# A change to a kernel

A Trainium2 kernel in raw Bass. Each change is traced through the code before it is run; then its result is given, and at the end why.

## The kernel

This version passes the check below. Parts that the changes do not touch are left out, as marked.

~~~python
from contextlib import ExitStack
import numpy as np
import concourse.bass as bass
from concourse import mybir
F32 = mybir.dt.float32
BF16 = mybir.dt.bfloat16
I32 = mybir.dt.int32
U32 = mybir.dt.uint32
ALU = mybir.AluOpType
ACT = mybir.ActivationFunctionType
AX = mybir.AxisListType
P = 128
SELU_ALPHA = 1.6732632423543772
SELU_SCALE = 1.0507009873554805
EPS = 1e-5
TWO_ONES = float(np.array([0x3F803F80], np.uint32).view(np.float32)[0])
# ... lines 17 to 23 stand in the diff
    NB = BINS1 - 1
    HD = D // H
    T = B * L // P
    F = g_wi.shape[1]
    FC = F // P
    E = e_wi.shape[0]
    NG = 4
    TG = T // NG
    GTOK = TG * P
    BG = GTOK // L
# ... lines 34 to 41 stand in the diff
    NC = T * CAND // P
    XWW = 3 * D + 4 * E
    MAXRI = T * CAND // CAP
    assert (L, D, NB, HD, P // CAND, CAP) == (64, P, 32, 8, TG, P)
    st = ExitStack()
    with st:
        def dram(name, shape, dt):
            return nc.dram_tensor(name, shape, dt, kind="Internal").ap()
        def sb(name, shape, dt, where=st):
# ... lines 51 to 57 stand in the diff
        ident_bf = sb("ident_bf", [P, P], BF16)
        lower = sb("lower", [P, P], BF16)
# ... lines 60 to 70 left out
        w_ei = sb("w_ei", [P, E, F], F32)
        w_eo = sb("w_eo", [P, E, FC, D], F32)
# ... lines 73 to 81 left out
        shift = sb("shift", [P, T], F32)
        lnalpha = sb("lnalpha", [P, 1], F32)
# ... lines 84 to 103 stand in the diff
        bin_f = sb("bin_f", [P, 1], F32, ab)
        bin_id = sb("bin_id", [P, 1], F32, ab)
        part_i = sb("part_i", [P, 2], I32, ab)
        jmask = sb("jmask", [P, JB], F32, ab)
        tab = sb("tab", [P, H], F32, ab)
        tab_last = sb("tab_last", [P, H], F32, ab)
# ... lines 110 to 120 left out
        posk = wf[:, 0:T * L * 3].rearrange("p (t k c) -> p t k c", t=T, c=3)
        df = wf2[:, 0:T * L * 3].rearrange("p (t k c) -> p t k c", t=T, c=3)
        d2 = wf[:, T * L * 3:T * L * 4].rearrange("p (t k) -> p t k", t=T)
        rt, sm, near = df[:, :, :, 0], df[:, :, :, 1], df[:, :, :, 2]
        dv = wf2[:, T * L * 3:T * L * 4].rearrange("p (t k) -> p t k", t=T)
        binv = sb("binv", [P, T, L], BF16, ab)
# ... lines 127 to 164 left out
        pair = [st.enter_context(nc.psum_tensor(f"pair{i}", [P, 1024], F32)) for i in range(4)]
        bank = [pair[i // 2][:, 512 * (i % 2):512 * (i % 2) + 512] for i in range(8)]
        SPS = [bank[0], bank[1], bank[2], bank[3]]
        PTP = [bank[4], bank[5]]
        OPS, MPS = bank[6], bank[7]
        YB = [OPS, MPS, PTP[1], OPS]
        NY = len(YB)
        SCB = [PTP[0], SPS[0]]
# ... lines 173 to 194 stand in the diff
            "hr_done", "y_mm", "yb_done", "y3_done", "sc_mm", "xw_done", "eb_mm", "eb_row"))
        mem_mm, mem_ev, y0_done, yr_done, gt1_ev, eo_scaled, g1_zero, vs_done = map(sem, (
            "mem_mm", "mem_ev", "y0_done", "yr_done", "gt1_ev", "eo_scaled", "g1_zero", "vs_done"))
        w3_done, f_done, gb_mm, gb_ready, back_mm, rsum_done, stats_done, rstd_done = map(sem, (
# ... lines 199 to 219 stand in the diff
                n[0] += 1
                ins.then_inc(s, 1)
                eng.wait_ge(s, first + n[0])
# ... lines 223 to 226 left out
        col = lambda v: v.rearrange("(p a) -> p a", a=1)
# ... lines 228 to 233 stand in the diff
            def load_x(g):
                sp.dma_start(X[:, tiles(g), :], xt_dram[:, tiles(g), :]).then_inc(d_x[g], 16)
            def load_cx(g):
                sp.dma_start(CX[:, tiles(g), :], cx_dram[:, tiles(g), :]).then_inc(d_cx[g], 16)
            def load_pos(g):
                for b2 in range(2):
                    src = pos.rearrange("(t b) k c -> b t (k c)", b=2)[b2:b2 + 1, tiles(g)]
                    sp.dma_start(posk[b2 * L:(b2 + 1) * L, tiles(g)].rearrange("p t k c -> p t (k c)"),
                                 src.broadcast_to([L, TG, L * 3])).then_inc(d_pos[g], 16)
            def store_bins(g):
                sp.wait_ge(bins_done, g + 1)
                for b2 in range(2):
                    sp.dma_start(bins_dram[tiles(g), :, :, b2, :].rearrange("t j i m -> (j i) t m"), binv[b2 * L:(b2 + 1) * L, tiles(g), :]
                                 ).then_inc(d_binw[g], 16)
            def spread_bins(t):
                if t % TG == 0:
                    sp.wait_ge(d_binw[t // TG], 32)
                if t >= 4:
# ... lines 252 to 329 stand in the diff
                    sp.dma_start(gbi[:, :], g_bi.rearrange("(c p) -> p c", p=P), allow_slow_non_contiguous=True).then_inc(d_gate, 16)
                    sp.dma_start(gbo_b[:, :], row(g_bo).broadcast_to([P, D])).then_inc(d_gate, 16)
# ... lines 332 to 340 stand in the diff
                sp.wait_ge(x_back[g], outer)
                sp.dma_start(out_dram[:, tiles(g), :], X[:, tiles(g), :]).then_inc(d_out, 16)
            sp.wait_ge(d_out, 16 * NG)
        @block.gpsimd
# ... lines 345 to 352 stand in the diff
                pool.wait_ge(xn_done, g + 1)
                nc.gpsimd.tensor_tensor(X[:, tiles(g), :], X[:, tiles(g), :], bo_b[:, :].unsqueeze(1).broadcast_to([P, TG, D]), ALU.add).then_inc(xb_done, 1)
            def differences(g):
                ts = tiles(g)
                pool.wait_ge(d_pos[g], 32)
                nc.gpsimd.tensor_tensor(df[:, ts], posq[:, ts, :].unsqueeze(2).broadcast_to([P, TG, L, 3]), posk[:, ts], ALU.subtract).then_inc(df_done[1], 1)
            def distances(g):
                ts = tiles(g)
# ... lines 361 to 371 stand in the diff
            def last2(g):
                pool.wait_ge(x2r_done, g + 1)
                pool.wait_ge(p1_done, g + 1)
                nc.gpsimd.tensor_tensor(XW[:, tiles(g), 2 * D:3 * D], x2r[:, :, :], XW[:, tiles(g), D:2 * D], ALU.subtract).then_inc(xw_done, 1)
                pool.wait_ge(xw_done, g + 1)
            nc.gpsimd.memset(lnalpha[:, :], float(np.log(SELU_ALPHA))).then_inc(pool_const, 1)
            pool.wait_ge(pool_const, WARM)
            link(nc.gpsimd.memset(half_neg[:, :], -0.5))
            link(nc.gpsimd.memset(ident[:, :], 0.0))
            nc.gpsimd.affine_select(out=ident[:, :], in_=ident[:, :], compare_op=ALU.not_equal, fill=1.0,
                                    base=0, pattern=[[-1, P]], channel_multiplier=1).then_inc(pool_const, 1)
# ... lines 383 to 412 stand in the diff
            link(nc.gpsimd.memset(ones_row[:, :], 1.0))
            link(nc.gpsimd.memset(lower[:, :], 1.0))
            nc.gpsimd.affine_select(out=lower[:, :], in_=lower[:, :], compare_op=ALU.is_gt, fill=0.0,
# ... lines 416 to 439 left out
            link(nc.gpsimd.tensor_tensor(Wr[:, :, :], Wt[:, :, :], w3[0], ALU.subtract))
            link(nc.gpsimd.tensor_copy(w3[1], Wr[:, :, :]))
            nc.gpsimd.tensor_tensor(w3[2], Wr[:, :, :], w3[1], ALU.subtract).then_inc(w3_done, 1)
        @block.scalar
# ... lines 444 to 455 stand in the diff
                act.wait_ge(ct_tr, g + 1)
                if g >= 2:
                    act.wait_ge(k_mm, g - 1)
# ... lines 459 to 469 stand in the diff
                    q = slice(h2 * L, (h2 + 1) * L)
                    nc.scalar.activation(VD[q, BG * g:BG * (g + 1), :, h2 * HD:(h2 + 1) * HD],
                                         (OPS, MPS)[g % 2][q, :].rearrange("p (b c d) -> p b c d", b=BG, c=HP), ACT.Copy).then_inc(v_ev, 1)
            def evac_xt(g):
                act.wait_ge(xt_tr, g + 1)
# ... lines 475 to 534 stand in the diff
            def norm2(g):
                act.wait_ge(shift_done, g + 1)
                for t in range(TG * g, TG * g + TG):
                    last = nc.scalar.activation(XN2[:, t, :], X[:, t, :], ACT.Identity, scale=rstd[:, t:t + 1], bias=shift[:, t:t + 1])
                last.then_inc(n2_done, 1)
            def first_part(g):
                act.wait_ge(n2_done, g + 1)
# ... lines 542 to 626 left out
        def _(dve):
            link, _n = chain(dve, dve_c)
            def statistics(g):
                dve.wait_ge(d_x[g], 16)
                for t in range(TG * g, TG * g + TG):
                    last = nc.vector.bn_stats(stats[:, t, :], X[:, t, :])
                link(last)
                for t in range(TG * g, TG * g + TG):
                    last = nc.vector.bn_aggr(mv[:, t, :], stats[:, t, :])
                link(last)
                nc.vector.tensor_scalar(vare[:, tiles(g)], mv[:, tiles(g), 1], EPS, None, ALU.add).then_inc(stats_ready, 1)
            def normalise(g):
                dve.wait_ge(rstd_done, g + 1)
                if g >= 2:
                    dve.wait_ge(xt_tr, g - 1)
# ... lines 642 to 676 stand in the diff
                    dve.wait_ge(s_mm, t - 1)
                nc.vector.tensor_scalar(OH[:, t % 2, :], BB[:, t % 4, :], bin_id[:, 0:1], None, ALU.is_equal).then_inc(oh_done, 1)
            def after_attention(r, t):
                if r is not None:
                    dve.wait_ge(wo_mm, r + 1)
                    nc.vector.tensor_tensor(X[:, r, :], X[:, r, :], MPS[:, P:2 * P], ALU.add).then_inc(x2_done, 1)
# ... lines 683 to 689 left out
                if t is not None:
# ... lines 691 to 693 left out
                    nc.vector.tensor_tensor(AO[:, t % 2, :].rearrange("p (c h d) -> p c h d", c=HP, h=2),
                                            o[:, :, 0:2 * HD].rearrange("p c (h d) -> p c h d", h=2),
                                            rsum[:, :].rearrange("p (c h) -> p c h", h=2).unsqueeze(3).broadcast_to([P, HP, 2, HD]),
                                            ALU.mult).then_inc(ao_done, 1)
                if r is not None:
                    dve.wait_ge(stats_done, r + 1)
                    nc.vector.bn_aggr(mv[:, r, :], stats[:, r, :]).then_inc(mv2_done, 1)
                    if r % TG == TG - 1:
                        dve.wait_ge(mv2_done, r + 1)
# ... lines 703 to 760 stand in the diff
                dve.wait_ge(s_mm, t + 1)
                rows = pair[t % 2][:, :].rearrange("p (i h k) -> p h i k", i=2, h=H)
                link(nc.vector.reduce_max(mx[:, t % 2], rows, AX.XY))
                if t >= 2:
                    dve.wait_ge(p_tr, 2 * (t - 1))
                nc.vector.tensor_tensor(PR[:, t % 2].rearrange("p h (i k) -> p h i k", i=2), rows,
                                        mx[:, t % 2].unsqueeze(2).unsqueeze(3).broadcast_to([P, H, 2, L // 2]), ALU.subtract).then_inc(sub_done, 1)
# ... lines 768 to 796 left out
            def choose():
                ts = slice(0, T)
# ... lines 799 to 843 left out
            ts = slice(0, T)
# ... lines 845 to 941 left out
        def _(pe):
            mm, tr = nc.tensor.matmul, nc.tensor.transpose
            def ctx_transposes(g):
                pe.wait_ge(d_cx[g], 16)
                if g >= 2:
                    pe.wait_ge(xt_ev, g - 1)
                for u in range(TG):
                    last = tr(PTP[g % 2][:, u * P:(u + 1) * P], CX[:, TG * g + u, :], ident[:, :])
                last.then_inc(ct_tr, 1)
# ... lines 951 to 959 stand in the diff
                for b in range(BG):
                    for h2 in range(2):
                        last = mm((OPS, MPS)[g % 2][h2 * L:(h2 + 1) * L, b * L:(b + 1) * L],
                                  CT[:, g % 2, b * L:(b + 1) * L], wv[:, h2], start=True, stop=True)
                last.then_inc(v_mm, 1)
            def x_transposes(g):
                pe.wait_ge(xn_done, g + 1)
                pe.wait_ge(ct_ev, g + 1)
                for u in range(TG):
                    last = tr(PTP[g % 2][:, u * P:(u + 1) * P], XN[:, g % 2, u, :], ident[:, :])
                last.then_inc(xt_tr, 1)
# ... lines 971 to 1007 stand in the diff
                for i in range(IB):
                    ih, i8_ = i // 8, i % 8
# ... lines 1010 to 1029 stand in the diff
                    if t >= 1:
                        pe.wait_ge(pt_ev, 2 * (t - 1) + half + 1)
                    else:
                        pe.wait_ge(xt_ev, NG)
# ... lines 1034 to 1049 left out
            def ao_transpose(t):
                pe.wait_ge(ao_done, t + 1)
                if t >= 1:
                    pe.wait_ge(x2_done, t)
                tr(MPS[:, 0:P], AO[:, t % 2, :], ident[:, :]).then_inc(ao_tr, 1)
# ... lines 1055 to 1067 stand in the diff
                    pe.wait_ge(n2_ev, g - 1)
                else:
                    pe.wait_ge(pt_ev, 2 * (T - 1 + g) - 1 + g)
                for u in range(TG):
                    last = tr(PTP[g % 2][:, u * P:(u + 1) * P], XN2[:, TG * g + u, :], ident[:, :])
# ... lines 1073 to 1084 left out
            for t in range(T):
# ... lines 1086 to 1088 left out
                p_transposes(t)
                if t >= 1:
# ... lines 1091 to 1105 stand in the diff
                last.then_inc(gb_mm, 1)
            def expert_corrections():
# ... lines 1108 to 1154 left out
            with pe.Fori(0, outer) as ro:
# ... lines 1156 to 1160 left out
                def places():
# ... lines 1162 to 1165 left out
                    mm(MPS[:, 0:NC * E].rearrange("p (q e) -> p q e", e=E), lower[:, :], memc[:, :, :], start=False, stop=True,
                       skip_group_check=True).then_inc(slot_mm, 1)
# ... lines 1168 to 1278 left out
~~~

## The check

Each version is built for the chip and then run in the instruction-level simulator with its race detector on. The run must end, and the outputs must be finite and agree with the reference within bounds. A version can fail by a data race, a semaphore race, a deadlock, NaN or inf, wrong values, a read of memory that it has not written, or a refusal by the build. The simulator fills memory that was never written with NaN and refuses most reads of bytes that still belong to an earlier tile. The race detector takes semaphore waits and drains, with what follows from them, as order. Queue order serves between TensorE's matmuls and transposes, except in the row-tile case below; on another engine it does not order a compute instruction's write after an earlier compute instruction's read, whatever the distance. It also counts as data races, when nothing orders them, two engines on one PSUM bank and 32-partition quadrant, reads included; two matmuls from different row tiles of one tiling mode into one bank and quadrant; and two Pool instructions in which different Q7 cores both read or both write the same 16 partitions, the cores being counted from each operand's start partition. A wait on an engine's compute instruction covers its earlier compute instructions. Most reads of SBUF or PSUM bytes last written under another tensor's name are refused, padding included.

## Change 1, to the kernel above

~~~diff
--- before.py
+++ after.py
@@ -17,7 +17,6 @@
 MAX_DIST = 5.0
 CAND = 32
 CAP = 128
-PRODUCTS = [(0, 0), (0, 1), (0, 2), (1, 0), (1, 1), (2, 0)]
 def build(nc, x, ctx_in, pos, Wq, bq, Wk, bk, Wv, bv, Wo, bo, emb, g_wi, g_bi, g_wo, g_bo, e_wi, e_bi, e_wo, e_bo, out):
     B, L, D = x.shape
     BINS1, H = emb.shape
@@ -34,8 +33,10 @@
     JB = P // NB
     IB = L // JB
     HP = H // 2
-    NPR = len(PRODUCTS)
-    KR = 2 * NPR * HD
+    JH = 8
+    KBUF = 3
+    RG = H // JH
+    RP = JH * HD
     VW = 2 * HD + 2
     SC = HD ** -0.5
     SLOTS = E * CAP
@@ -51,7 +52,6 @@
             return where.enter_context(nc.sbuf_tensor(name, shape, dt))
         def sem(name):
             return st.enter_context(nc.semaphore(name))
-        part_dram = {s: dram(f"part_dram_{s}", [P, n, B * L], BF16) for s, n in (("q", 3), ("k", 3))}
         bins_dram = dram("bins_dram", [T, JB, IB, 2, L], BF16)
         X = sb("X", [P, T, D], F32)
         ident = sb("ident", [P, P], F32)
@@ -84,20 +84,21 @@
         junk = sb("junk", [P, 1], F32)
         ab = ExitStack()
         posq = sb("posq", [P, T, 3], F32, ab)
+        posT = sb("posT", [T, P * 3], F32, ab)
         CX = XN2
         early = XW[:, :, :].rearrange("p t w -> p (t w)").bitcast(F32)
         XCT = early[:, 0:4 * GTOK].rearrange("p (a n) -> p a n", a=4)
         XN = early[:, 4 * GTOK:6 * GTOK].rearrange("p (a t d) -> p a t d", a=2, t=TG)
         XT, CT = XCT[:, 0:2, :], XCT[:, 2:4, :]
         w_q = sb("w_q", [P, D], F32, ab)
+        w_k = sb("w_k", [P, D], F32, ab)
         w_att = sb("w_att", [P, 4, D], F32, ab)
+        brow = sb("brow", [1, 5, D], F32, ab)
         bcols = sb("bcols", [P, 4], F32, ab)
         bo_b = sb("bo_b", [P, D], F32, ab)
-        KS = sb("KS", [KR, 2, HP, 2, GTOK], BF16, ab)
-        QS = sb("QS", [KR, 2, HP, GTOK], BF16, ab)
-        rest = sb("rest", [P, GTOK], F32, ab)
-        PBUF = {"q": 3, "k": 2}
-        parts = {s: sb(f"parts_{s}", [P, PBUF[s], 3, GTOK], BF16, ab) for s in "qk"}
+        KT = sb("KT", [P, 2, GTOK], F32, ab)
+        KD = sb("KD", [P, KBUF, JH, GTOK], F32, ab)
+        QT = sb("QT", [P, NG, GTOK], F32, ab)
         VD = sb("VD", [P, B, HP, VW], F32, ab)
         BB = sb("BB", [P, 4, IB * P], BF16, ab)
         OH = sb("OH", [P, 2, IB * P], BF16, ab)
@@ -173,22 +174,22 @@
         BKB = [SPS[1], SPS[2], SPS[3], SPS[0]]
         LGB = [PTP[0], PTP[1], MPS, SPS[0]]
         KQB = {"k": [SPS[0], SPS[1]], "q": [SPS[2], SPS[3]]}
-        d_posq, oh_done, q_parts, k_parts, q_mid, s_mm, pool_c, d_out = map(sem, (
-            "d_posq", "oh_done", "q_parts", "k_parts", "q_mid", "s_mm", "pool_c", "d_out"))
+        d_posq, oh_done, posq_tr, posq_done, bias_tr, perm_done, s_first, s_mm, pool_c, d_out = map(sem, (
+            "d_posq", "oh_done", "posq_tr", "posq_done", "bias_tr", "perm_done", "s_first", "s_mm", "pool_c", "d_out"))
         stats_ready, d_small, xn_done, xb_done, d_wk, d_wv, d_wq, d_tab = map(sem, (
             "stats_ready", "d_small", "xn_done", "xb_done", "d_wk", "d_wv", "d_wq", "d_tab"))
-        ct_tr, k_mm, v_mm, ct_ev, k_hi, v_ev, xt_tr, q_mm = map(sem, (
-            "ct_tr", "k_mm", "v_mm", "ct_ev", "k_hi", "v_ev", "xt_tr", "q_mm"))
-        xt_ev, q_hi, ge_done, d_gate, d_eb, d_ew, ao_tr, wo_mm = map(sem, (
-            "xt_ev", "q_hi", "ge_done", "d_gate", "d_eb", "d_ew", "ao_tr", "wo_mm"))
+        ct_tr, k_mm, v_mm, ct_ev, k_ev, v_ev, xt_tr, q_mm = map(sem, (
+            "ct_tr", "k_mm", "v_mm", "ct_ev", "k_ev", "v_ev", "xt_tr", "q_mm"))
+        xt_ev, q_ev, ge_done, d_gate, d_eb, d_ew, ao_tr, wo_mm = map(sem, (
+            "xt_ev", "q_ev", "ge_done", "d_gate", "d_eb", "d_ew", "ao_tr", "wo_mm"))
         aot_ev, sub_done, exp_done, pv_mm, p_tr, pt_ev, n2_tr, n2_ev = map(sem, (
             "aot_ev", "sub_done", "exp_done", "pv_mm", "p_tr", "pt_ev", "n2_tr", "n2_ev"))
         consts2, h_mm, sg_done, cnt_done, xc_mm, xc_ev, g1_tr, xg_mm = map(sem, (
             "consts2", "h_mm", "sg_done", "cnt_done", "xc_mm", "xc_ev", "g1_tr", "xg_mm"))
-        xg_ev, g2_tr, gt2_ev, eh_mm, se_done, he_done, dve_c, k_r = map(sem, (
-            "xg_ev", "g2_tr", "gt2_ev", "eh_mm", "se_done", "he_done", "dve_c", "k_r"))
-        q_r, x2_done, mv2_done, n2_done, ao_done, lg_mm, lg_ev, rank_mm = map(sem, (
-            "q_r", "x2_done", "mv2_done", "n2_done", "ao_done", "lg_mm", "lg_ev", "rank_mm"))
+        xg_ev, g2_tr, gt2_ev, eh_mm, se_done, he_done, dve_c = map(sem, (
+            "xg_ev", "g2_tr", "gt2_ev", "eh_mm", "se_done", "he_done", "dve_c"))
+        x2_done, mv2_done, n2_done, ao_done, lg_mm, lg_ev, rank_mm = map(sem, (
+            "x2_done", "mv2_done", "n2_done", "ao_done", "lg_mm", "lg_ev", "rank_mm"))
         cnt_half, dve_outer, g1_done, slot_mm, dve_inner, g2_done, ws_mm, wsl_done = map(sem, (
             "cnt_half", "dve_outer", "g1_done", "slot_mm", "dve_inner", "g2_done", "ws_mm", "wsl_done"))
         hr_done, y_mm, yb_done, y3_done, sc_mm, xw_done, eb_mm, eb_row = map(sem, (
@@ -199,21 +200,18 @@
             "w3_done", "f_done", "gb_mm", "gb_ready", "back_mm", "rsum_done", "stats_done", "rstd_done"))
         var2_done, shift_done, p0_done, p1_done, x2r_done, pool_const, dve_const, d_late = map(sem, (
             "var2_done", "shift_done", "p0_done", "p1_done", "x2r_done", "pool_const", "dve_const", "d_late"))
-        WARM, IDENT, PART, KEYS0, KEYS1, VD_ONES, CONSTS = range(1, 8)
-        VD_ZERO, JMASK, BIN_ID, BQ_SCALED, BD_READY, WQ_SCALED = 1, 2, 3, 4, 4 + JB, 5 + JB
+        WARM, IDENT, PART, KEYS, VD_ONES, CONSTS = 1, 2, 3, 4, 4 + KBUF, 5 + KBUF
+        VD_ZERO, BIASES, WQ_SCALED, BD_READY = 1, 2, 3, 3 + JB
         oc3_done = [sem(f"oc3_done{half}") for half in range(2)]
-        sq_done, root_done, rt_done, edge_done, bins_done = map(sem, ("sq_done", "root_done", "rt_done", "edge_done", "bins_done"))
-        df_done, d2_clamped, near_done = ([sem(f"{name}_{who}") for who in ("dve", "pool")] for name in ("df_done", "d2_clamped", "near_done"))
+        sq_done, root_done, bins_done = map(sem, ("sq_done", "root_done", "bins_done"))
+        df_done, d2_done = ([sem(f"{name}_{who}") for who in ("dve", "pool")] for name in ("df_done", "d2_done"))
         by_maker = lambda sems, g: (sems[0], 1) if g == 0 else (sems[1], g)
         d_pos, d_binw = ([sem(f"{name}{g}") for g in range(NG)] for name in ("d_pos", "d_binw"))
         d_cx = [sem(f"d_cx{g}") for g in range(NG)]
         d_x = [sem(f"d_x{g}") for g in range(NG)]
         x_back = [sem(f"x_back{q}") for q in range(NC)]
         d_bb = [sem(f"d_bb{i}") for i in range(4)]
-        d_part = {s: [sem(f"d_{s}part{i}") for i in range(PBUF[s])] for s in "qk"}
-        d_stack = {s: [sem(f"d_{s}stack{i}") for i in range(2)] for s in "qk"}
-        STORES = {"k": 1, "q": 3}
-        STACKS = {"k": 2 * NPR, "q": NPR}
+        d_kd = [sem(f"d_kd{g}") for g in range(NG)]
         def chain(eng, s, first=0):
             n = [0]
             def link(ins):
@@ -228,6 +226,8 @@
         pos_dram = pos.rearrange("b l c -> (b l) c").rearrange("(t p) c -> p t c", p=P)
         row = lambda v: v.rearrange("(a n) -> a n", a=1)
         tiles = lambda g: slice(TG * g, TG * (g + 1))
+        by_head = lambda a: a.rearrange("p (r j d) -> p r j d", r=RG, j=JH)
+        by_turns = lambda a: a.rearrange("p (r d j) -> p r j d", r=RG, j=JH)
         block = st.enter_context(nc.Block())
         @block.sync
         def _(sp):
@@ -252,78 +252,48 @@
                     sp.wait_ge(oh_done, t - 3)
                 sp.dma_start(BB[:, t % 4, :], bins_dram[t].rearrange("j i b m -> j (i b m)").unsqueeze(0).broadcast_to([NB, JB, IB * P])
                              ).then_inc(d_bb[t % 4], 16)
-            def store_keys(g):
-                sp.wait_ge(k_parts, g + 1)
-                now = slice(GTOK * g, GTOK * (g + 1))
-                sp.dma_start(part_dram["k"][:, :, now], parts["k"][:, g % PBUF["k"]]).then_inc(d_part["k"][g % PBUF["k"]], 16)
-            def store_query_part(g, i):
-                sp.wait_ge((q_hi, q_mid, q_parts)[i], g + 1)
-                now = slice(GTOK * g, GTOK * (g + 1))
-                sp.dma_start(part_dram["q"][:, i, now], parts["q"][:, g % PBUF["q"], i, :]).then_inc(d_part["q"][g % PBUF["q"]], 16)
-            def stack_keys(g):
-                sp.wait_ge(d_part["k"][g % PBUF["k"]], 16 * STORES["k"] * (g // PBUF["k"] + 1))
-                if g >= 2:
-                    sp.wait_ge(s_mm, TG * (g - 1))
+            def spread_keys(g):
+                sp.wait_ge(k_ev, g + 1)
+                if g < KBUF:
+                    sp.wait_ge(pool_const, KEYS + g)
                 else:
-                    sp.wait_ge(pool_const, KEYS0 + g)
-                now = slice(GTOK * g, GTOK * (g + 1))
-                for h2 in range(2):
-                    for n in range(NPR):
-                        sp.dma_start(KS[h2 * KR // 2 + n:(h2 + 1) * KR // 2:NPR, g % 2, :, h2, :],
-                                     part_dram["k"][:, PRODUCTS[n][1], now].rearrange("(c h d) t -> h d c t", h=2, d=HD)[h2]
-                                     ).then_inc(d_stack["k"][g % 2], 16)
-            def stack_queries(g):
-                sp.wait_ge(d_part["q"][g % PBUF["q"]], 16 * STORES["q"] * (g // PBUF["q"] + 1))
-                if g >= 2:
-                    sp.wait_ge(s_mm, TG * (g - 1))
-                now = slice(GTOK * g, GTOK * (g + 1))
-                for n in range(NPR):
-                    sp.dma_start(QS[n:KR:NPR, g % 2], part_dram["q"][:, PRODUCTS[n][0], now].rearrange("(c r) t -> r c t", c=HP)
-                                 ).then_inc(d_stack["q"][g % 2], 16)
+                    sp.wait_ge(s_mm, TG * (g - KBUF + 1))
+                for j in range(JH):
+                    sp.dma_start(KD[j::JH, g % KBUF, j, :], KT[j::JH, g % 2, :]).then_inc(d_kd[g], 16)
+            def load_expert(e):
+                sp.dma_start(w_ei[:, e, :], e_wi[e]).then_inc(d_ew, 16)
+                sp.dma_start(w_eo[:, e, :, :], e_wo[e].rearrange("(c p) h -> p c h", p=P)).then_inc(d_ew, 16)
+            sp.dma_start(posT[:, :], pos.rearrange("b l c -> (b l c)").rearrange("(t n) -> t n", t=T)).then_inc(d_posq, 16)
+            load_pos(0)
             load_x(0)
-            load_pos(0)
-            sp.dma_start(posq[:, :, :], pos_dram).then_inc(d_posq, 16)
             load_cx(1)
             load_x(1)
             load_cx(2)
             load_x(2)
+            load_pos(1)
             load_cx(3)
             load_x(3)
-            sp.dma_start(bcols[:, 2:3], col(bv)).then_inc(d_late, 16)
+            load_pos(2)
+            load_pos(3)
             sp.dma_start(w_att[:, 3, :], Wo).then_inc(d_late, 16)
             sp.dma_start(bo_b[:, :], row(bo).broadcast_to([P, D])).then_inc(d_late, 16)
-            load_pos(1)
-            load_pos(2)
-            store_keys(0)
-            store_query_part(0, 0)
+            spread_keys(0)
             store_bins(0)
-            stack_keys(0)
-            store_query_part(0, 1)
-            store_query_part(0, 2)
             spread_bins(0)
-            load_pos(3)
-            stack_queries(0)
             spread_bins(1)
-            store_keys(1)
-            for i in range(3):
-                store_query_part(1, i)
+            spread_keys(1)
             spread_bins(2)
-            stack_keys(1)
-            stack_queries(1)
-            store_keys(2)
+            spread_keys(2)
             spread_bins(3)
-            store_keys(3)
-            for g in range(2, NG):
-                for i in range(3):
-                    store_query_part(g, i)
             store_bins(1)
             for t in range(4, T):
                 spread_bins(t)
                 if t in (5, 7):
                     store_bins(2 + t // 7)
-                if t in (2 * TG - 1, 3 * TG - 1):
-                    stack_keys((t + 1) // TG)
-                    stack_queries((t + 1) // TG)
+                if t == 2 * TG - 1:
+                    spread_keys(NG - 1)
+                if t >= T - E:
+                    load_expert(t - (T - E))
                 if t == TG + 2:
                     sp.dma_start(w_gi[:, :], g_wi).then_inc(d_gate, 16)
                     sp.dma_start(w_go[:, :, :], g_wo.rearrange("(c p) h -> p c h", p=P)).then_inc(d_gate, 16)
@@ -332,9 +302,6 @@
                 if t == 2 * TG + 1:
                     sp.dma_start(ebi[:, :, :], e_bi.rearrange("e (c p) -> p e c", p=P), allow_slow_non_contiguous=True).then_inc(d_eb, 16)
                     sp.dma_start(ebo_rows[1:2, :, :], e_bo.rearrange("(a e) h -> a e h", a=1)).then_inc(d_eb, 16)
-            for e in range(E):
-                sp.dma_start(w_ei[:, e, :], e_wi[e]).then_inc(d_ew, 16)
-                sp.dma_start(w_eo[:, e, :, :], e_wo[e].rearrange("(c p) h -> p c h", p=P)).then_inc(d_ew, 16)
             sp.wait_ge(cnt_done, 1)
             outer = sp.value_load(cnt_i[0:1, 0:1], min_val=1, max_val=P // CAND)
             for g in range(NG):
@@ -345,8 +312,8 @@
         def _(pool):
             link, _n = chain(pool, pool_c)
             def zero_keys(a):
-                nc.gpsimd.memset(KS[:, a].rearrange("p c h n -> p (c h n)").bitcast(F32), 0.0).then_inc(pool_const, 1)
-                pool.wait_ge(pool_const, KEYS0 + a)
+                nc.gpsimd.memset(KD[:, a].rearrange("p j n -> p (j n)"), 0.0).then_inc(pool_const, 1)
+                pool.wait_ge(pool_const, KEYS + a)
             def inverse_std(g):
                 nc.gpsimd.tensor_tensor(rstd[:, tiles(g)], vare[:, tiles(g)], half_neg[:, :], ALU.pow).then_inc(rstd_done, 1)
             def add_bo(g):
@@ -361,11 +328,7 @@
                 pool.wait_ge(sq_done, g + 1)
                 link(nc.gpsimd.tensor_tensor(d2[:, ts], df[:, ts, :, 0], df[:, ts, :, 1], ALU.add))
                 link(nc.gpsimd.tensor_tensor(d2[:, ts], d2[:, ts], df[:, ts, :, 2], ALU.add))
-                nc.gpsimd.tensor_scalar(d2[:, ts], d2[:, ts], 1e-30, 1e30, ALU.max, ALU.min).then_inc(d2_clamped[1], 1)
-            def edges(g):
-                ts = tiles(g)
-                pool.wait_ge(edge_done, g + 1)
-                nc.gpsimd.tensor_tensor(near[:, ts], sm[:, ts], d2[:, ts], ALU.subtract).then_inc(near_done[1], 1)
+                nc.gpsimd.tensor_scalar(d2[:, ts], d2[:, ts], 1e-30, 1e30, ALU.max, ALU.min).then_inc(d2_done[1], 1)
             def rest2(g):
                 pool.wait_ge(p0_done, g + 1)
                 nc.gpsimd.tensor_tensor(x2r[:, :, :], XN2[:, tiles(g), :], XW[:, tiles(g), 0:D], ALU.subtract).then_inc(x2r_done, 1)
@@ -383,30 +346,28 @@
             pool.wait_ge(pool_const, IDENT)
             nc.gpsimd.iota(part_i[:, 0:1], [[0, 1]], base=0, channel_multiplier=1).then_inc(pool_const, 1)
             pool.wait_ge(pool_const, PART)
-            zero_keys(0)
-            zero_keys(1)
+            for a in range(KBUF):
+                zero_keys(a)
             pool.wait_ge(dve_const, VD_ZERO)
             link(nc.gpsimd.memset(VD[0:L, :, :, 2 * HD:2 * HD + 1], 1.0))
             nc.gpsimd.memset(VD[L:P, :, :, 2 * HD + 1:VW], 1.0).then_inc(pool_const, 1)
             pool.wait_ge(pool_const, VD_ONES)
-            for g in range(2):
-                pool.wait_ge(stats_ready, g + 1)
-                inverse_std(g)
-            pool.wait_ge(d_posq, 16)
+            pool.wait_ge(stats_ready, 1)
+            inverse_std(0)
+            pool.wait_ge(posq_done, 1)
             differences(1)
+            pool.wait_ge(stats_ready, 2)
+            inverse_std(1)
+            distances(1)
             pool.wait_ge(stats_ready, 3)
             inverse_std(2)
-            distances(1)
             differences(2)
             pool.wait_ge(stats_ready, 4)
             inverse_std(3)
             distances(2)
             differences(3)
-            edges(1)
             distances(3)
-            edges(2)
-            edges(3)
-            pool.wait_ge(d_late, 48)
+            pool.wait_ge(d_late, 32)
             for g in range(NG):
                 add_bo(g)
             nc.gpsimd.memset(neg_alpha[:, :], -SELU_ALPHA)
@@ -444,12 +405,12 @@
         def _(act):
             act.dma_start(CX[:, tiles(0), :], cx_dram[:, tiles(0), :]).then_inc(d_cx[0], 16)
             act.dma_start(w_att[:, 1, :], Wk).then_inc(d_wk, 16)
+            act.dma_start(w_att[:, 0, :], Wq).then_inc(d_wq, 16)
+            for i, v in enumerate((bq, bk, bv)):
+                act.dma_start(brow[:, i, :], row(v)).then_inc(d_small, 16)
+            act.dma_start(w_att[:, 2, :], Wv).then_inc(d_wv, 16)
             act.dma_start(tab[:, :], emb[0:NB, :].unsqueeze(1).broadcast_to([NB, JB, H])).then_inc(d_tab, 16)
             act.dma_start(tab_last[:, :], emb[NB:NB + 1, :].broadcast_to([P, H])).then_inc(d_tab, 16)
-            act.dma_start(w_att[:, 0, :], Wq).then_inc(d_wq, 16)
-            for i, v in enumerate((bq, bk)):
-                act.dma_start(bcols[:, i:i + 1], col(v)).then_inc(d_small, 16)
-            act.dma_start(w_att[:, 2, :], Wv).then_inc(d_wv, 16)
             act.wait_ge(pool_const, WARM)
             nc.scalar.activation(junk[:, :], lnalpha[:, :], ACT.Sqrt)
             def evac_ct(g):
@@ -459,11 +420,11 @@
                     act.wait_ge(v_mm, g - 1)
                 nc.scalar.activation(CT[:, g % 2, :].rearrange("p (b i j) -> p b i j", b=BG, j=JB),
                                      PTP[g % 2][:, :].rearrange("p (b j i) -> p b i j", b=BG, j=JB), ACT.Copy).then_inc(ct_ev, 1)
-            def k_first(g):
+            def evac_k(g):
                 act.wait_ge(k_mm, g + 1)
-                if g >= PBUF["k"]:
-                    act.wait_ge(d_part["k"][g % PBUF["k"]], 16 * STORES["k"] * (g // PBUF["k"]))
-                nc.scalar.activation(parts["k"][:, g % PBUF["k"], 0, :], KQB["k"][g % 2][:, :], ACT.Identity, bias=bcols[:, 1:2]).then_inc(k_hi, 1)
+                if g >= 2:
+                    act.wait_ge(d_kd[g - 2], 16 * JH)
+                nc.scalar.activation(KT[:, g % 2, :], KQB["k"][g % 2][:, :], ACT.Identity, bias=bcols[:, 1:2]).then_inc(k_ev, 1)
             def values(g):
                 act.wait_ge(v_mm, g + 1)
                 for h2 in range(2):
@@ -475,60 +436,56 @@
                 if g >= 2:
                     act.wait_ge(q_mm, g - 1)
                 nc.scalar.activation(XT[:, g % 2, :], PTP[g % 2][:, :], ACT.Copy).then_inc(xt_ev, 1)
-            def q_first(g):
+            def evac_q(g):
                 act.wait_ge(q_mm, g + 1)
-                if g >= PBUF["q"]:
-                    act.wait_ge(d_part["q"][g % PBUF["q"]], 16 * STORES["q"] * (g // PBUF["q"]))
-                nc.scalar.activation(parts["q"][:, g % PBUF["q"], 0, :], KQB["q"][g % 2][:, :], ACT.Identity, bias=bcols[:, 3:4]).then_inc(q_hi, 1)
+                nc.scalar.activation(QT[:, g, :], KQB["q"][g % 2][:, :], ACT.Identity, bias=bcols[:, 3:4]).then_inc(q_ev, 1)
             def square(g):
                 act.wait_ge(*by_maker(df_done, g))
                 nc.scalar.activation(df[:, tiles(g)], df[:, tiles(g)], ACT.Square).then_inc(sq_done, 1)
             def root(g):
-                act.wait_ge(*by_maker(d2_clamped, g))
+                act.wait_ge(*by_maker(d2_done, g))
                 nc.scalar.activation(dv[:, tiles(g)], d2[:, tiles(g)], ACT.Sqrt).then_inc(root_done, 1)
-            def edge(g):
-                act.wait_ge(rt_done, g + 1)
-                nc.scalar.activation(sm[:, tiles(g)], rt[:, tiles(g)], ACT.Square, scale=MAX_DIST / NB).then_inc(edge_done, 1)
+            act.wait_ge(d_wk, 16)
+            nc.scalar.activation(by_turns(w_k[:, :]), by_head(w_att[:, 1, :]), ACT.Copy).then_inc(perm_done, 1)
+            act.wait_ge(d_small, 48)
+            for i in range(2):
+                last = nc.scalar.activation(by_turns(brow[:, 3 + i, :]), by_head(brow[:, i, :]), ACT.Copy)
+            last.then_inc(perm_done, 1)
             evac_ct(0)
             square(0)
-            act.wait_ge(d_small, 32)
-            k_first(0)
+            act.wait_ge(dve_const, BIASES)
+            evac_k(0)
             root(0)
             evac_ct(1)
-            edge(0)
             evac_xt(0)
             act.wait_ge(pool_const, VD_ONES)
             values(0)
-            act.wait_ge(dve_const, BQ_SCALED)
-            q_first(0)
-            k_first(1)
+            evac_k(1)
+            evac_q(0)
+            square(1)
+            evac_ct(2)
             evac_xt(1)
-            square(1)
             values(1)
-            q_first(1)
-            evac_ct(2)
-            k_first(2)
+            evac_k(2)
+            evac_q(1)
             root(1)
-            square(2)
             evac_ct(3)
             evac_xt(2)
-            edge(1)
+            square(2)
             values(2)
-            k_first(3)
+            evac_k(3)
+            evac_q(2)
+            evac_xt(3)
             root(2)
-            q_first(2)
-            evac_xt(3)
-            edge(2)
+            values(3)
+            evac_q(3)
             square(3)
-            values(3)
-            q_first(3)
             root(3)
-            edge(3)
             nc.scalar.activation(junk[:, :], lnalpha[:, :], ACT.Exp)
             def aot(t):
                 act.wait_ge(ao_tr, t + 1)
                 if t == 0:
-                    act.wait_ge(d_late, 48)
+                    act.wait_ge(d_late, 32)
                 if t >= 2:
                     act.wait_ge(wo_mm, t - 1)
                 nc.scalar.activation(AOT[:, t % 2, :], MPS[:, 0:P], ACT.Identity, bias=bcols[:, 2:3]).then_inc(aot_ev, 1)
@@ -642,35 +599,17 @@
                 for t in range(TG * g, TG * g + TG):
                     last = nc.vector.tensor_scalar(XN[:, g % 2, t % TG, :], X[:, t, :], mv[:, t, 0:1], rstd[:, t:t + 1], ALU.subtract, ALU.mult)
                 last.then_inc(xn_done, 1)
-            def nearest(g):
+            def negative_bins(g):
                 ts = tiles(g)
                 dve.wait_ge(root_done, g + 1)
                 link(nc.vector.tensor_scalar(dv[:, ts], dv[:, ts], NB / MAX_DIST, 2.0 ** 23, ALU.mult, ALU.add))
-                nc.vector.tensor_scalar(rt[:, ts], dv[:, ts], -2.0 ** 23, None, ALU.add).then_inc(rt_done, 1)
-            def negative_bins(g):
-                ts = tiles(g)
-                if g == 0:
-                    dve.wait_ge(edge_done, g + 1)
-                    nc.vector.tensor_tensor(near[:, ts], sm[:, ts], d2[:, ts], ALU.subtract).then_inc(near_done[0], 1)
-                dve.wait_ge(*by_maker(near_done, g))
-                nc.vector.scalar_tensor_tensor(out=binv[:, ts, :], in0=near[:, ts], scalar=0.0, in1=rt[:, ts], op0=ALU.is_gt, op1=ALU.subtract).then_inc(bins_done, 1)
+                link(nc.vector.tensor_scalar(rt[:, ts], dv[:, ts], -2.0 ** 23, None, ALU.add))
+                link(nc.vector.scalar_tensor_tensor(out=sm[:, ts], in0=rt[:, ts], scalar=(MAX_DIST / NB) ** 2, in1=rt[:, ts], op0=ALU.mult, op1=ALU.mult))
+                link(nc.vector.tensor_tensor(near[:, ts], sm[:, ts], d2[:, ts], ALU.is_gt))
+                nc.vector.tensor_tensor(binv[:, ts, :], near[:, ts], rt[:, ts], ALU.subtract).then_inc(bins_done, 1)
             def shifts2(g):
                 dve.wait_ge(rstd_done, NG + g + 1)
                 nc.vector.scalar_tensor_tensor(out=shift[:, tiles(g)], in0=mv[:, tiles(g), 0], scalar=-1.0, in1=rstd[:, tiles(g)], op0=ALU.mult, op1=ALU.mult).then_inc(shift_done, 1)
-            def split(s, g):
-                hi, bias, done_r, done = ((k_hi, bcols[:, 1:2], k_r, k_parts), (q_hi, bcols[:, 3:4], q_r, q_parts))[s == "q"]
-                dve.wait_ge(hi, g + 1)
-                p3 = parts[s][:, g % PBUF[s]]
-                nc.vector.scalar_tensor_tensor(out=rest[:, :], in0=KQB[s][g % 2][:, :], scalar=bias, in1=p3[:, 0, :],
-                                               op0=ALU.add, op1=ALU.subtract).then_inc(done_r, 1)
-                dve.wait_ge(done_r, g + 1)
-                if s == "q":
-                    nc.vector.tensor_copy(p3[:, 1, :], rest[:, :]).then_inc(q_mid, 1)
-                    dve.wait_ge(q_mid, g + 1)
-                else:
-                    link(nc.vector.tensor_copy(p3[:, 1, :], rest[:, :]))
-                nc.vector.tensor_tensor(p3[:, 2, :], rest[:, :], p3[:, 1, :], ALU.subtract).then_inc(done, 1)
-                dve.wait_ge(done, g + 1)
             def one_hot(t):
                 dve.wait_ge(d_bb[t % 4], 16 * (t // 4 + 1))
                 if t >= 2:
@@ -703,58 +642,48 @@
                         g = r // TG
                         nc.vector.tensor_scalar(vare[:, tiles(g)], mv[:, tiles(g), 1], EPS, None, ALU.add).then_inc(var2_done, 1)
             nc.vector.memset(VD[:, :, :, :], 0.0).then_inc(dve_const, 1)
+            first = tiles(0)
+            dve.wait_ge(posq_tr, 1)
+            nc.vector.tensor_copy(posq[:, :, :], MPS[:, 0:3 * T].rearrange("p (c t) -> p t c", c=3)).then_inc(posq_done, 1)
+            dve.wait_ge(posq_done, 1)
+            dve.wait_ge(d_pos[0], 32)
+            nc.vector.tensor_tensor(df[:, first], posq[:, first, :].unsqueeze(2).broadcast_to([P, TG, L, 3]), posk[:, first], ALU.subtract).then_inc(df_done[0], 1)
+            dve.wait_ge(bias_tr, 1)
+            link(nc.vector.tensor_copy(bcols[:, 1:3], OPS[:, 1:3]))
+            nc.vector.tensor_scalar(bcols[:, 3:4], OPS[:, 0:1], SC, None, ALU.mult).then_inc(dve_const, 1)
+            statistics(0)
+            dve.wait_ge(sq_done, 1)
+            link(nc.vector.tensor_tensor(d2[:, first], df[:, first, :, 0], df[:, first, :, 1], ALU.add))
+            link(nc.vector.tensor_tensor(d2[:, first], d2[:, first], df[:, first, :, 2], ALU.add))
+            nc.vector.tensor_scalar(d2[:, first], d2[:, first], 1e-30, 1e30, ALU.max, ALU.min).then_inc(d2_done[0], 1)
+            dve.wait_ge(d_wq, 16)
+            nc.vector.tensor_scalar(by_turns(w_q[:, :]), by_head(w_att[:, 0, :]), SC, None, ALU.mult).then_inc(dve_const, 1)
+            normalise(0)
+            negative_bins(0)
+            statistics(1)
             dve.wait_ge(pool_const, IDENT)
-            nc.vector.reduce_sum(jmask[:, :], ident[:, :].rearrange("p (b j) -> p j b", j=JB), AX.X).then_inc(dve_const, 1)
+            link(nc.vector.reduce_sum(jmask[:, :], ident[:, :].rearrange("p (b j) -> p j b", j=JB), AX.X))
             dve.wait_ge(pool_const, PART)
             link(nc.vector.tensor_scalar(part_i[:, 1:2], part_i[:, 0:1], JB.bit_length() - 1, None, ALU.logical_shift_right))
             link(nc.vector.tensor_copy(bin_f[:, :], part_i[:, 1:2]))
-            nc.vector.tensor_scalar(bin_id[:, :], bin_f[:, :], -1.0, None, ALU.mult).then_inc(dve_const, 1)
-            dve.wait_ge(d_small, 32)
-            nc.vector.tensor_scalar(bcols[:, 3:4], bcols[:, 0:1], SC, None, ALU.mult).then_inc(dve_const, 1)
+            link(nc.vector.tensor_scalar(bin_id[:, :], bin_f[:, :], -1.0, None, ALU.mult))
+            normalise(1)
+            statistics(2)
             dve.wait_ge(d_tab, 32)
             link(nc.vector.tensor_tensor(tab[:, :], tab[:, :], tab_last[:, :], ALU.subtract))
             link(nc.vector.tensor_copy(tab_h[:, 0], tab[:, :]))
             link(nc.vector.tensor_tensor(tab_r[:, :], tab[:, :], tab_h[:, 0], ALU.subtract))
             link(nc.vector.tensor_copy(tab_h[:, 1], tab_r[:, :]))
             link(nc.vector.tensor_tensor(tab_h[:, 2], tab_r[:, :], tab_h[:, 1], ALU.subtract))
-            dve.wait_ge(dve_const, BQ_SCALED)
             for j in range(JB):
                 nc.vector.tensor_scalar(BD[:, :, :, j], tab_h[:, :, :], jmask[:, j:j + 1], None, ALU.mult).then_inc(dve_const, 1)
-            first = tiles(0)
-            statistics(0)
-            dve.wait_ge(d_pos[0], 32)
-            dve.wait_ge(d_posq, 16)
-            nc.vector.tensor_tensor(df[:, first], posq[:, first, :].unsqueeze(2).broadcast_to([P, TG, L, 3]), posk[:, first], ALU.subtract).then_inc(df_done[0], 1)
-            dve.wait_ge(d_wq, 16)
-            nc.vector.tensor_scalar(w_q[:, :], w_att[:, 0, :], SC, None, ALU.mult).then_inc(dve_const, 1)
-            normalise(0)
-            dve.wait_ge(sq_done, 1)
-            link(nc.vector.tensor_tensor(d2[:, first], df[:, first, :, 0], df[:, first, :, 1], ALU.add))
-            link(nc.vector.tensor_tensor(d2[:, first], d2[:, first], df[:, first, :, 2], ALU.add))
-            nc.vector.tensor_scalar(d2[:, first], d2[:, first], 1e-30, 1e30, ALU.max, ALU.min).then_inc(d2_clamped[0], 1)
-            split("k", 0)
-            nearest(0)
-            statistics(1)
-            negative_bins(0)
-            normalise(1)
-            split("q", 0)
-            split("k", 1)
-            statistics(2)
             normalise(2)
-            split("q", 1)
-            split("k", 2)
-            nearest(1)
             statistics(3)
+            normalise(3)
             one_hot(0)
-            normalise(3)
-            negative_bins(1)
-            split("k", 3)
-            nearest(2)
-            split("q", 2)
             one_hot(1)
-            negative_bins(2)
-            split("q", 3)
-            nearest(3)
+            for g in range(1, NG - 1):
+                negative_bins(g)
             for t in range(T):
                 if t >= 2 and (t - 2) % TG == 0:
                     dve.wait_ge(xb_done, (t - 2) // TG + 1)
@@ -951,9 +880,13 @@
             def project_k(g):
                 pe.wait_ge(ct_ev, g + 1)
                 if g >= 2:
-                    pe.wait_ge(k_r, g - 1)
-                mm(KQB["k"][g % 2][:, :], w_att[:, 1, :], CT[:, g % 2, :], start=True, stop=True).then_inc(k_mm, 1)
+                    pe.wait_ge(k_ev, g - 1)
+                mm(KQB["k"][g % 2][:, :], w_k[:, :], CT[:, g % 2, :], start=True, stop=True).then_inc(k_mm, 1)
             def project_v(g):
+                if g == 0:
+                    pe.wait_ge(dve_const, BIASES)
+                if g == 1:
+                    pe.wait_ge(posq_done, 1)
                 if g >= 2:
                     pe.wait_ge(v_ev, 2 * (g - 1))
                 wv = w_att[:, 2, :].rearrange("p (c h d) -> p h c d", h=2, d=HD)
@@ -971,37 +904,46 @@
             def project_q(g):
                 pe.wait_ge(xt_ev, g + 1)
                 if g >= 2:
-                    pe.wait_ge(q_r, g - 1)
+                    pe.wait_ge(q_ev, g - 1)
                 mm(KQB["q"][g % 2][:, :], w_q[:, :], XT[:, g % 2, :], start=True, stop=True).then_inc(q_mm, 1)
             pe.wait_ge(pool_const, IDENT)
+            pe.wait_ge(d_posq, 16)
+            for c in range(3):
+                last = tr(MPS[:, c * T:(c + 1) * T], posT[:, c::3], ident[0:T, 0:T])
+            last.then_inc(posq_tr, 1)
             ctx_transposes(0)
+            pe.wait_ge(perm_done, 2)
+            for i in range(3):
+                last = tr(OPS[:, i:i + 1], brow[:, (3, 4, 2)[i], :], ident[0:1, 0:1])
+            last.then_inc(bias_tr, 1)
             ctx_transposes(1)
-            pe.wait_ge(d_wk, 16)
+            pe.wait_ge(perm_done, 1)
             project_k(0)
-            x_transposes(0)
             pe.wait_ge(d_wv, 16)
             project_v(0)
             project_k(1)
-            x_transposes(1)
+            x_transposes(0)
             pe.wait_ge(dve_const, WQ_SCALED)
             project_q(0)
+            ctx_transposes(2)
             project_v(1)
-            ctx_transposes(2)
+            x_transposes(1)
+            project_k(2)
             project_q(1)
-            project_k(2)
             ctx_transposes(3)
             project_v(2)
+            x_transposes(2)
             project_k(3)
-            x_transposes(2)
-            project_v(3)
             project_q(2)
             x_transposes(3)
+            project_v(3)
+            project_q(3)
             def biases(t):
                 two = 2 * (t % 2)
                 if t == 0:
                     pe.wait_ge(dve_const, BD_READY)
                 if t < 2:
-                    pe.wait_ge((k_r, q_r)[t], NG)
+                    pe.wait_ge((k_ev, q_ev)[t], NG)
                 else:
                     pe.wait_ge(sub_done, t - 1)
                 pe.wait_ge(oh_done, t + 1)
@@ -1010,20 +952,20 @@
                     o = SPS[two + ih][:, :].rearrange("p (h i j) -> p i h j", h=H, i=8)[:, i8_]
                     for s in range(3):
                         mm(o, OH[:, t % 2, i * P:(i + 1) * P], BD[:, s], start=(i8_ == 0 and s == 0), stop=False, skip_group_check=True)
-            def scores(t):
+            def scores(t, turn):
                 g, two = t // TG, 2 * (t % 2)
-                if t % TG == 0:
-                    for s in "qk":
-                        pe.wait_ge(d_stack[s][g % 2], 16 * STACKS[s] * (g // 2 + 1))
-                for c in range(HP):
-                    for ih in range(2):
-                        for b2 in range(2):
-                            q0 = (t % TG) * P + b2 * L
-                            last = mm(SPS[two + ih][b2 * L:(b2 + 1) * L, c * L:(c + 1) * L],
-                                      QS[:, g % 2, c, q0:q0 + L],
-                                      KS[:, g % 2, c, :, q0 + ih * (L // 2):q0 + (ih + 1) * (L // 2)],
-                                      start=False, stop=True, skip_group_check=True)
-                last.then_inc(s_mm, 1)
+                if turn == 1:
+                    pe.wait_ge(s_first, t + 1)
+                elif t % TG == 0:
+                    pe.wait_ge(d_kd[g], 16 * JH)
+                    pe.wait_ge(q_ev, g + 1)
+                for r in range(RG):
+                    ih, rows = (r + turn) % 2, slice(r * RP, (r + 1) * RP)
+                    for b2 in range(2):
+                        q0 = (t % TG) * P + b2 * L
+                        last = mm(SPS[two + ih][b2 * L:(b2 + 1) * L, r * JH * L // 2:(r + 1) * JH * L // 2], QT[rows, g, q0:q0 + L],
+                                  KD[rows, g % KBUF, :, q0 + ih * (L // 2):q0 + (ih + 1) * (L // 2)], start=False, stop=True, skip_group_check=True)
+                last.then_inc((s_first, s_mm)[turn], 1)
             def p_transposes(t):
                 pe.wait_ge(exp_done, t + 1)
                 for half in range(2):
@@ -1055,13 +997,14 @@
             def out_project(t):
                 pe.wait_ge(aot_ev, t + 1)
                 if t == 0:
-                    pe.wait_ge(d_late, 48)
+                    pe.wait_ge(d_late, 32)
                 mm(MPS[:, P:2 * P], AOT[:, t % 2, :], w_att[:, 3, :], start=True, stop=True).then_inc(wo_mm, 1)
             biases(0)
-            project_q(3)
-            scores(0)
+            scores(0, 0)
             biases(1)
-            scores(1)
+            scores(0, 1)
+            scores(1, 0)
+            scores(1, 1)
             def n2_transposes(g):
                 pe.wait_ge(n2_done, g + 1)
                 if g >= 2:
@@ -1091,15 +1034,16 @@
                     ao_transpose(t - 1)
                 if t + 2 < T:
                     biases(t + 2)
+                    scores(t + 2, 0)
                 if t == T - 2:
                     n2_transposes(0)
                 if t == T - 1:
                     hidden(0, 1)
                 p_v(t)
+                if t + 2 < T:
+                    scores(t + 2, 1)
                 if t >= 1:
                     out_project(t - 1)
-                if t + 2 < T:
-                    scores(t + 2)
             def gate_correction():
                 for c in range(FC):
                     last = mm(OPS[:, 0:D], neg_alpha[:, :], w_go[:, c, :], start=(c == 0), stop=(c == FC - 1))
~~~

### Trace

1. The diff, hunk by hunk.
- Constants: `PRODUCTS` goes; `JH = 8`, `KBUF = 3`, `RG = H // JH`, `RP = JH * HD` arrive. D = 128 and HD = 8 give H = 16, HP = 8, RG = 2, RP = 64, JB = 4, IB = 16. TG = 4, so T = 16, GTOK = 512, BG = 8.
- Buffers: `part_dram`, `KS`, `QS`, `rest`, `parts` go; `posT`, `w_k`, `brow`, `KT`, `KD`, `QT` arrive.
- Semaphores: `posq_tr`, `posq_done`, `bias_tr`, `perm_done`, `s_first`, `k_ev`, `q_ev`, `d2_done`, `d_kd[g]`; new counts for `pool_const` and `dve_const`.
- SP: `spread_keys`, `posT` load, `d_late` down to 32, `load_expert` moved into the t loop.
- Pool: `zero_keys` on `KD`, `edges` removed, new order.
- ACT: loads of `brow`, permuting copies, `evac_k`, `evac_q`, new order.
- DVE: `posq` and `bcols` read from MPS and OPS; `negative_bins` merged; `split` removed.
- PE: new transposes into MPS and OPS; `scores(t, turn)` on 64-row tiles.

2. Counts. `pool_const`: lnalpha 1, ident 2, iota 3, `zero_keys` 4, 5, 6 (`KEYS + a`), VD ones 7 = `4 + KBUF`; CONSTS 8 follows. `dve_const`: VD memset 1, `bcols[:, 3:4]` 2, `w_q` 3, four BD writes 4 to 7 = `3 + JB`. `d_small` has three DMAs and is waited at 48; `d_late` two and 32; `d_kd[g]` eight and `16 * JH` = 128; `d_posq` one and 16. All agree.

3. Space, per partition. Old: KS 32 KiB, QS 16, rest 2, parts 9 + 6 = 65 KiB. New: KD 3·8·512·4 = 48 KiB, KT 4, QT 8, posT 1.5, w_k 0.5, brow 2.5 = 64.5 KiB. The total shrinks slightly.

4. Values. `by_turns` output, `by_head` input: column r·64 + d·8 + j receives head (r, j), dimension d. So the KT and QT partitions r·64 + d·8 + j hold head r·8 + j. `KD[j::JH, buf, j, :]` takes the partitions congruent to j and other partitions keep the memset zero, so block j over rows r contracts only head r·8 + j. The output columns are `r*256 : (r+1)*256` = (j, 32 keys), i.e. h·32 + k, the layout `biases` writes with "p (h i j)". bq and bk are permuted to `brow[:, 3]`, `brow[:, 4]`; the transposes place (bq', bk', bv) in OPS columns 0, 1, 2; `bcols[:, 1:3]` = bk', bv and `bcols[:, 3]` = bq'·SC. V and `aot` stay unpermuted. Turn 0 covers (r0, ih0), (r1, ih1); turn 1 the other two. `posq[p, t, c]` comes from MPS column c·16 + t = `posT[t, 3p + c]`, which is right. The bin test `sm > d2` equals the old `sm - d2 > 0`. Partition-stepped DMA patterns are in dim 0, which is where the DMA takes partitions from. The fp32 K = 64 matmul has both operands on `rows`, start 0 or 64.

5. Row tiles in `scores`. The Trainium skill, "PSUM — Partial Sum Buffer", states that different row tiles writing one bank and quadrant need synchronisation. Within a turn, r0 and r1 write different banks. Turn 1 reverses them and waits `s_first, t + 1`, closing turn 0 against turn 1 of the same t. Across t: scores(t, 1) puts r0 into SPS[two+1], and scores(t+2, 0) puts r1 there. `biases(t+2)` waits `sub_done, t + 1`, which follows DVE's `s_mm, t + 1` wait. `biases` is full-array, another tiling mode, and so queue order serves there.

6. MPS and OPS early. DVE reads MPS after `posq_tr`, OPS after `bias_tr`. `project_v(0)` writes OPS after `dve_const, BIASES`, the last OPS read; `project_v(1)` writes MPS after `posq_done`. Later V uses wait `v_ev`. In the old order `project_v(3)` preceded `x_transposes(3)`, so `xt_ev, NG` covered `values` early ones; now ACT runs `values(3)` after `evac_xt(3)`. Does MPS reuse by `ao_transpose(0)` follow `values(3)`? `biases(1)` waits `q_ev, NG`, and `evac_q(3)` comes after `values(3)` on ACT, so it is covered.

7. PTP banks. `ctx_transposes(2)` waits `xt_ev, 1`, which covers `evac_ct(0)` and `evac_ct(1)` earlier on ACT; `x_transposes(g)` waits `ct_ev, g + 1`; `ctx_transposes(3)` waits `xt_ev, 2`. Each PTP write follows the last read.

8. KT, KD, QT. `evac_k(2)` waits `d_kd[0]` full before overwriting KT slot 0; `evac_k(3)` waits `d_kd[1]`. `spread_keys(3)` waits `s_mm, 4`, all scores of group 0 on KD slot 0. It is issued after `spread_bins(7)`, which waits `oh_done, 4`; `one_hot(3)` needs `s_mm, 2` only. `store_bins(3)` at t = 7 precedes it and needs `bins_done` 4, from the DVE loop whose lines are left out. KQB reuse of SPS: `biases(0)` waits `k_ev, 4`, `biases(1)` `q_ev, 4`.

9. Deadlock at the start. DVE: posq copy needs PE (IDENT, d_posq); df(0); `bias_tr` needs `perm_done` 2, ACT's first work; `sq_done` 1 needs `evac_ct(0)` then `square(0)`, both met; `normalise(0)` needs Pool's `inverse_std(0)`. ACT `evac_k(0)` gets BIASES. `negative_bins(0)` needs `root(0)`, after `evac_k(0)`. Pool `differences(1)` needs `d_pos[1]`, loaded before any SP wait. `distances(1)` needs `square(1)`, after `evac_q(0)`, which needs `xn_done` 1 only. `stats_ready` 3 precedes `normalise(2)`; `normalise(1)` needs `inverse_std(1)`, before `distances(1)`. `inverse_std(3)` follows `differences(2)`; `normalise(3)` waits `xt_tr, 2`. SP `spread_keys(2)` needs `evac_k(2)`, needing `d_kd[0]`, issued first. `one_hot(0)`, `one_hot(1)` need bins 0 and 1, issued before `spread_keys(2)`. No cycle forms.

10. Same-engine neighbours. ACT: the two `brow` copies write different rows; `w_k` is independent. DVE: `bcols[:, 1:3]` linked; `bcols[:, 3]` is disjoint. BD writes read `tab_h` (linked) and `jmask` (linked); the removed `BQ_SCALED` wait is replaced by links. `negative_bins` chains are linked; the final `binv` op reads `near`, `rt` of its group, and the next group writes other tiles. `rt`, `sm`, `near` overwrite `df`, which Pool read in `distances(g)`; `root_done` follows `d2_done`, closing it. For g = 0 DVE's own reads were linked. `near` reads `d2` after `root_done` too. `statistics(1)` writes other tiles of `stats`. `vare` of group 0 is read by Pool before nothing rewrites it early.

11. Pool cores. `zero_keys` self-waits each time. `inverse_std` and `differences` start at partition 0 in all operands. The VD memsets on `0:L` and `L:P` are separated by a link and touch disjoint partitions; the following instruction waits VD_ONES.

12. Semaphore ordering. `perm_done` is incremented twice by ACT in order; waits at 2 then 1 are unambiguous. `pool_const` increments are each self-waited. `dve_const` increments come from DVE alone, in order. `load_expert` writes `w_ei`, `w_eo`, allocated outside `ab`, for t ≥ T − E; E is not printed, and if E ≤ 12 all experts load. `XWW = 3D + 4E` in bf16 must hold 6·512 fp32 over 16 tiles, 384 elements, which fixes no upper bound; the number of experts is left unshown, so no fault is shown. `bcols[:, 0]` is now never written, and no printed line reads it. Wo bias `bo_b` is waited at `d_late, 32`.

13. Forecast. No printed line shows a fault. The riskiest new access is turn 1 of `scores` writing a bank from the other row tile, closed by `pe.wait_ge(s_first, t + 1)`; next is the KD slot reuse, closed by `s_mm, TG * (g - KBUF + 1)`. Residual risk lies in the builder's handling of fp32 64-row matmuls and 1-partition transposes, and in the unseen DVE loop. The version is expected to pass.

Verdict before the run: it passes the check (chance of passing: 66 in 100).

### Result

The version passed the check.

## Why change 1 passed

A near version failed with a data race:

~~~text
PsumBankConflict: PSUM bank conflict (core 0): PE WRITE(pair0) and the earlier PE WRITE(pair0) both use PSUM bank 0, partitions 0-31, and nothing orders them: the earlier instruction is PE instruction #159 and engine PE is only synchronized with PE instructions through #93. PSUM collision: two Tensor Engine matmuls from different row tiles (stationary operands at SBUF partitions 0 and 64, tiling mode 32x64) write the same PSUM bank quadrant (partitions 0-63 and 0-63) without ordering. The PE array runs different row tiles of one tiling mode concurrently; on trn2 this is NRT error 1004 (PSUM_COLLISION) at 4 or more fp32 columns per matmul and silently wrong sums at 1-2 columns.
[cut]
~~~

From that version to this one (the hunks that bear on the fault; 7 others are left out):

~~~diff
--- before.py
+++ after.py
@@ -34,5 +34,6 @@
     IB = L // JB
     HP = H // 2
-    JH = 4
+    JH = 8
+    KBUF = 3
     RG = H // JH
     RP = JH * HD
@@ -174,6 +175,6 @@
         LGB = [PTP[0], PTP[1], MPS, SPS[0]]
         KQB = {"k": [SPS[0], SPS[1]], "q": [SPS[2], SPS[3]]}
-        d_posq, oh_done, posq_tr, posq_done, bias_tr, perm_done, s_mm, pool_c, d_out = map(sem, (
-            "d_posq", "oh_done", "posq_tr", "posq_done", "bias_tr", "perm_done", "s_mm", "pool_c", "d_out"))
+        d_posq, oh_done, posq_tr, posq_done, bias_tr, perm_done, s_first, s_mm, pool_c, d_out = map(sem, (
+            "d_posq", "oh_done", "posq_tr", "posq_done", "bias_tr", "perm_done", "s_first", "s_mm", "pool_c", "d_out"))
         stats_ready, d_small, xn_done, xb_done, d_wk, d_wv, d_wq, d_tab = map(sem, (
             "stats_ready", "d_small", "xn_done", "xb_done", "d_wk", "d_wv", "d_wq", "d_tab"))
@@ -948,17 +953,18 @@
                     for s in range(3):
                         mm(o, OH[:, t % 2, i * P:(i + 1) * P], BD[:, s], start=(i8_ == 0 and s == 0), stop=False, skip_group_check=True)
-            def scores(t):
+            def scores(t, turn):
                 g, two = t // TG, 2 * (t % 2)
-                if t % TG == 0:
+                if turn == 1:
+                    pe.wait_ge(s_first, t + 1)
+                elif t % TG == 0:
                     pe.wait_ge(d_kd[g], 16 * JH)
                     pe.wait_ge(q_ev, g + 1)
-                for turn in range(2):
-                    for r in range(RG):
-                        ih, rows = (r + turn) % 2, slice(r * RP, (r + 1) * RP)
-                        for b2 in range(2):
-                            q0 = (t % TG) * P + b2 * L
-                            last = mm(SPS[two + ih][b2 * L:(b2 + 1) * L, r * P:(r + 1) * P], QT[rows, g, q0:q0 + L],
-                                      KD[rows, g, :, q0 + ih * (L // 2):q0 + (ih + 1) * (L // 2)], start=False, stop=True, skip_group_check=True)
-                last.then_inc(s_mm, 1)
+                for r in range(RG):
+                    ih, rows = (r + turn) % 2, slice(r * RP, (r + 1) * RP)
+                    for b2 in range(2):
+                        q0 = (t % TG) * P + b2 * L
+                        last = mm(SPS[two + ih][b2 * L:(b2 + 1) * L, r * JH * L // 2:(r + 1) * JH * L // 2], QT[rows, g, q0:q0 + L],
+                                  KD[rows, g % KBUF, :, q0 + ih * (L // 2):q0 + (ih + 1) * (L // 2)], start=False, stop=True, skip_group_check=True)
+                last.then_inc((s_first, s_mm)[turn], 1)
             def p_transposes(t):
                 pe.wait_ge(exp_done, t + 1)
@@ -995,7 +1001,9 @@
                 mm(MPS[:, P:2 * P], AOT[:, t % 2, :], w_att[:, 3, :], start=True, stop=True).then_inc(wo_mm, 1)
             biases(0)
-            scores(0)
+            scores(0, 0)
             biases(1)
-            scores(1)
+            scores(0, 1)
+            scores(1, 0)
+            scores(1, 1)
             def n2_transposes(g):
                 pe.wait_ge(n2_done, g + 1)
@@ -1027,4 +1035,5 @@
                 if t + 2 < T:
                     biases(t + 2)
+                    scores(t + 2, 0)
                 if t == T - 2:
                     n2_transposes(0)
@@ -1032,8 +1041,8 @@
                     hidden(0, 1)
                 p_v(t)
+                if t + 2 < T:
+                    scores(t + 2, 1)
                 if t >= 1:
                     out_project(t - 1)
-                if t + 2 < T:
-                    scores(t + 2)
             def gate_correction():
                 for c in range(FC):
~~~

The riskiest place was `scores`. The change splits the contraction over partition ranges, `rows = slice(r * RP, (r + 1) * RP)`, so the matmuls become row tiles. The rule is in the Trainium skill, "PSUM — Partial Sum Buffer": different row tiles must not write one bank and quadrant at the same time, and software has to order them. The message states the same rule.

The near version had `JH = 4`, so RG = 4 and RP = 32. Row groups 0 and 2 (stationary partitions 0 and 64) get the same `ih` in one turn and write `SPS[two + ih]`, partitions 0-63, with no wait between them. That is likely the pair named: bank 0, "partitions 0 and 64, tiling mode 32x64".

With `JH = 8`, RG = 2: the two tiles of a turn take opposite `ih`, hence different banks. The swap of banks in turn 1 is held by `pe.wait_ge(s_first, t + 1)`, and `s_first` is incremented on the last matmul of turn 0. `JH = 8` without that wait was not run. The larger `KD` has three slots; slot 0 is refilled after `sp.wait_ge(s_mm, TG * (g - KBUF + 1))`, which is 4. Nothing was run on a chip.

The trace in hindsight. Step 5 decided it: opposite banks within a turn, `s_first` between turns. Its "`biases(t+2)` waits `sub_done, t + 1`" is right: it is the value of `pe.wait_ge(sub_done, t - 1)` at t + 2. Step 6 draws a false contrast with "now ACT runs `values(3)` after `evac_xt(3)`": the old ACT order also ran `values(3)` after `evac_xt(3)`, and only PE's `project_v(3)` and `x_transposes(3)` changed places; its conclusion from `q_ev, NG` holds. Step 12 goes beyond the printed code in "`pool_const` increments are each self-waited": the first has `pool.wait_ge(pool_const, WARM)`, but the increment after `lower` lies in left-out lines, so "each" is unshown. Step 8 rested on the left-out DVE loop for `bins_done` 4; step 12 on the unprinted E and on unseen readers of `bcols[:, 0]`. The run settles, for the simulator only, the doubts on 64-row fp32 matmuls, 1-partition transposes and the expert loads.

To carry over. When a change slices a matmul's contraction into partition ranges, list for each range the PSUM bank and quadrant it writes, and check that any two ranges of one tiling mode sharing both have a wait or an explicit drain between them; queue order on TensorE does not serve across row tiles of one tiling mode.
